# A change to a kernel

A Trainium2 kernel in raw Bass for eight cores. Each change is traced through the code before it is run; then its result is given, and at the end why.

## The inputs

From the reference program:

~~~python
kernel_name = 'mk_sandwich_d2_jaxref_1024_98ed29'
~~~

The reference program's inputs, by name, type and shape, before any split over the cores:

~~~text
L0_attn_x: float32 [16, 2048, 1024]
L0_attn_wq: float32 [1024, 256]
L0_attn_bq: float32 [256]
L0_attn_wqc: float32 [256, 896]
L0_attn_bqc: float32 [896]
L0_attn_wqr: float32 [1024, 128]
L0_attn_bqr: float32 [128]
L0_attn_wkv: float32 [1024, 256]
L0_attn_bkv: float32 [256]
L0_attn_wkr: float32 [1024, 128]
L0_attn_bkr: float32 [128]
L0_attn_wkc: float32 [256, 896]
L0_attn_bkc: float32 [896]
L0_attn_wv: float32 [256, 1024]
L0_attn_bv: float32 [1024]
L0_attn_wo: float32 [1024, 1024]
L0_attn_bo: float32 [1024]
L0_ffn_W_fc: float32 [4096, 1024]
L0_ffn_ln_w: float32 [4096]
L0_ffn_ln_b: float32 [4096]
L0_ffn_W_proj: float32 [1024, 4096]
L1_attn_w_qkv: float32 [1024, 3072]
L1_attn_w_out: float32 [1024, 1024]
L1_attn_b_out: float32 [1024]
L1_attn_mask_logits: float32 [33]
L1_ffn_q_node_w: float32 [15, 1024]
L1_ffn_q_node_b: float32 [15]
L1_ffn_q_w1: float32 [16, 1024, 64]
L1_ffn_q_b1: float32 [16, 64]
L1_ffn_q_w2: float32 [16, 64, 1024]
L1_ffn_q_b2: float32 [16, 1024]
L1_ffn_k_node_w: float32 [15, 1024]
L1_ffn_k_node_b: float32 [15]
L1_ffn_k_w1: float32 [16, 1024, 64]
L1_ffn_k_b1: float32 [16, 64]
L1_ffn_k_w2: float32 [16, 64, 1024]
L1_ffn_k_b2: float32 [16, 1024]
L1_ffn_v_node_w: float32 [15, 1024]
L1_ffn_v_node_b: float32 [15]
L1_ffn_v_w1: float32 [16, 1024, 64]
L1_ffn_v_b1: float32 [16, 64]
L1_ffn_v_w2: float32 [16, 64, 1024]
L1_ffn_v_b2: float32 [16, 1024]
~~~

## The kernel

This version passes the check below. Parts that the changes do not touch are left out, as marked.

~~~python
import math
import numpy as np
from contextlib import ExitStack
import concourse.bass as bass
import concourse.mybir as mybir
from concourse.bass_utils import run_bass_kernel_spmd
F32 = mybir.dt.float32
BF16 = mybir.dt.bfloat16
AF = mybir.ActivationFunctionType
ALU = mybir.AluOpType
AX = mybir.AxisListType
P = 128
S = 2048
D = 1024
NT = 16
NQB = 4
NSEQ = 2
# ... lines 18 to 22 left out
MXC = 112
XT_KB, K_KB, V_KB, Q_KB, WO_KB = 0, 32, 64, 97, 129
STG_KB, PT_KB, QZ_KB, POST_KB = 145, 153, 159, 179
TRI_KB, E16_KB, ONEROW_KB, MX_KB = 191, 191.25, 191.53125, 191.78125
EC_KB, SUM_KB, REC_KB, ROW_KB, G_KB, NW_KB = 192, 194, 196, 197, 199, 203
ONES_KB = 205.5
ARENA_KB = 206
class Queue:
# ... lines 31 to 36 left out
    def put(self, fn, after=(), signal=True, landing=None):
# ... lines 38 to 42 left out
        for name, tok in most.items():
# ... lines 44 to 56 left out
    def run(self, e):
        for fn, waits, inc in self.items:
            last = None
            if waits and self.attach and fn is not None:
# ... lines 61 to 85 left out
        self.idx = idx
        self.free = []
        self.ready = 0.0
class Side:
    def __init__(self):
        self.gens = []
    def add(self, gen):
        self.gens.append(gen)
    def step(self, n=1):
        for _ in range(n):
            for _ in range(len(self.gens)):
# ... lines 97 to 102 left out
                if waits is not True:
                    break
class Ctx:
    def __init__(self, nc, stack):
# ... lines 107 to 112 left out
        self.gp = Queue(sem("gp"), True)
        self.sp = Queue(sem("sp"), True)
        self.nland = 0
        self.arena = stack.enter_context(
            nc.sbuf_tensor("arena", [P, int(ARENA_KB * 512)], BF16))
# ... lines 118 to 121 left out
        self.bank = [Bank(i) for i in range(8)]
        self.side = Side()
# ... lines 124 to 130 left out
    def bf(self, kb, n, p0=0, p1=P):
        o = int(round(kb * 512))
        return self.arena[p0:p1, o:o + n]
    def f32(self, kb, n, p0=0, p1=P):
        o = int(round(kb * 512))
        return self.arena[p0:p1, o:o + 2 * n].bitcast(F32)
# ... lines 137 to 145 left out
    def ps(self, b, n=1):
        return self.pall[:, b * 512:(b + n) * 512]
    def psbf(self, b):
        return self.pall[:, b * 512:(b + 1) * 512].bitcast(BF16)
    def mm(self, out, lhsT, rhs, start, stop, after=(), signal=False):
        return self.pe.put(lambda e: e.matmul(out, lhsT, rhs, start=start, stop=stop),
                           after, signal)
    def tr(self, out, in_, ident, after=(), signal=False):
# ... lines 154 to 157 left out
    def activ(self, out, in_, func, bias=0.0, scale=1.0, after=()):
        return self.act.put(
            lambda e: e.activation(out, in_, func, bias=bias, scale=scale), after)
    def tt(self, q, out, a, b, op, after=()):
        return q.put(lambda e: e.tensor_tensor(out, a, b, op), after)
    def ts(self, q, out, a, s1, s2, op0, op1=None, after=(), accum=None):
        if op1 is None:
            return q.put(lambda e: e.tensor_scalar(out, a, s1, None, op0,
                                                   accum_out=accum), after)
        return q.put(lambda e: e.tensor_scalar(out, a, s1, s2, op0, op1,
                                               accum_out=accum), after)
    def stt(self, q, out, a, s, b, op0, op1, after=()):
        return q.put(lambda e: e.scalar_tensor_tensor(out, a, s, b, op0, op1), after)
    def copy(self, q, out, in_, after=()):
        return q.put(lambda e: e.tensor_copy(out, in_), after)
    def red(self, out, in_, op, after=(), absval=None):
        return self.dve.put(
            lambda e: e.tensor_reduce(out, in_, AX.X, op, apply_absolute_value=absval),
            after)
    def memset(self, q, ap, v, after=()):
        return q.put(lambda e: e.memset(ap, v), after)
    def dmat(self, out, in_, landing, after=()):
        return self.sp.put(lambda e: e.dma_start_transpose(out, in_), after,
                           landing=landing)
    def dma(self, out, in_, landing, after=(), q=None):
        return (q or self.sp).put(lambda e: e.dma_start(out=out, in_=in_), after,
                                  landing=landing)
    def tick(self, dt, ns=1, nb=0):
# ... lines 186 to 204 left out
    def take(self, n=1, first=False):
        while True:
            ready = [b for b in self.xpool if b.ready <= self.now]
            if len(ready) >= n and (first or not self.want):
                break
            self.want = self.want or first
            yield True
        if first:
            self.want = False
        ready.sort(key=lambda b: b.idx)
        got = ready[:n]
        for b in got:
            self.xpool.remove(b)
        return got
    def give(self, banks, tok, lag):
        for b in banks:
            b.free = [tok]
            b.ready = self.now + lag
            self.xpool.append(b)
def v3(ap, a, b):
    return ap.rearrange("p (a b) -> p a b", a=a)
def dims(ap, shape):
    return bass.AP(ap.tensor, ap.offset, [list(ap.ap[0])] + shape)
def host_prep(inp):
# ... lines 229 to 259 left out
    nb = np.zeros((80, 1), np.float32)
    for i, t in enumerate(("q", "k", "v")):
        nw[:, 32 * i:32 * i + 15] = np.asarray(inp[f"L1_ffn_{t}_node_w"]).T
        nb[32 * i:32 * i + 15, 0] = np.asarray(inp[f"L1_ffn_{t}_node_b"])
        nb[32 * i + 15, 0] = 1.0
# ... lines 265 to 268 left out
        b2 = np.zeros((MXC, 1024), np.float32)
# ... lines 270 to 272 left out
    d["l1f_nb"] = nb
    return d
def host_consts():
# ... lines 276 to 284 left out
    sn = np.sin(emb).T.copy()
# ... lines 286 to 306 left out
    mx = np.zeros((16, 16), np.float32)
    for leaf in range(16):
        mx[15, leaf] = -4.0
        cur = 0
        for lev in range(4):
            bit = (leaf >> (3 - lev)) & 1
            if bit:
                mx[cur, leaf] += 1.0
            else:
                mx[cur, leaf] -= 1.0
                mx[15, leaf] += 1.0
            cur = 2 * cur + 1 + bit
    mh = np.zeros((3, 80, 1024), np.float32)
    mxx = np.zeros((80, MXC), np.float32)
    mxx[15, 48:] = -4.0
    for i in range(3):
        mh[i, 32 * i:32 * i + 16] = np.repeat(mx, 64, axis=1) * BIG
        mxx[32 * i:32 * i + 16, 16 * i:16 * i + 16] = mx
    c["c_mh"] = mh
    c["c_mx"] = mxx
    return c
INPUTS = {
    "x_in": (NSEQ, S, D), "c_ident": (P, P), "c_cos": (P, S), "c_sin": (P, S),
    "c_tri": (P, P), "c_e16": (P, 142), "c_ec": (P, 1024), "c_dftc": (33, 128),
    "c_dfts": (33, 128), "c_dftk": (33, 1), "c_mh": (3, 80, 1024), "c_mx": (80, MXC),
# ... lines 332 to 340 left out
for _t in "qkv":
    INPUTS[f"l1f_{_t}_w1"] = (1024, 1024)
    INPUTS[f"l1f_{_t}_w2"] = (1024, 1024)
    INPUTS[f"l1f_{_t}_b1"] = (P, 8)
    INPUTS[f"l1f_{_t}_b2"] = (MXC, 1024)
CAST = ["l1f_v_w1", "l1f_v_w2", "l1f_k_w1", "l1f_k_w2",
        "l1f_q_w1", "l1f_q_w2"]
def declare(nc, k):
    d = {}
    for n, shape in INPUTS.items():
        d[n] = nc.dram_tensor(n, list(shape), F32, kind="ExternalInput").ap()
    inner = lambda n, shape, dt: nc.dram_tensor(n, shape, dt, kind="Internal").ap()
    d["z"] = inner("z_scr", [NSEQ, S, D], F32)
    d["wfc"] = inner("wfc_scr", [8, P, 8 * 512], BF16)
# ... lines 355 to 360 stand in the diff
    k.d = d
def emit_consts(k):
    d = k.d
    k.tri = k.bf(TRI_KB, 128)
    k.e16 = k.bf(E16_KB, 142)
    k.onerow = k.bf(ONEROW_KB, 128)
    k.mx = k.bf(MX_KB, MXC, 0, 80)
    k.ec = k.bf(EC_KB, 1024)
    k.rec = k.bf(REC_KB, 512)
    k.brow = k.bf(ROW_KB, 1024)
    k.ones = k.f32(ONES_KB, 128)
    k.onesb = dims(k.bf(ONES_KB, 256)[:, 1:2], [[2, 128]])
    k.i16 = k.col(16)
    k.epsneg = k.col(1)
    k.half = k.col(1)
    z = k.memset(k.gp, k.onerow, 0.0)
    t = [k.memset(k.gp, k.ones, 1.0), k.memset(k.gp, k.epsneg, -0.5),
         k.memset(k.gp, k.half, 0.5), k.memset(k.gp, k.rec, 0.0),
         k.memset(k.gp, k.brow, 0.0),
         k.memset(k.gp, k.onerow[0:1, :], 1.0, [z])]
    k.t_ones = t[-1]
    k.bias = {}
    for n in ("l0_bq", "l0_bkv", "l0_bqc", "l0_bkc", "l0_bqr", "l0_bkr",
              "l1f_q_b1", "l1f_k_b1", "l1f_v_b1", "l0f_lnw"):
        k.bias[n] = k.col(INPUTS[n][1])
    k.nb = k.col(1)[0:80, :]
    k.cnegs = [[k.col(1) for _ in range(NT)] for _ in range(NSEQ)]
    k.scr = [dict(st=k.col(12), ag=k.col(2), ve=k.col(1), rs=k.col(1)) for _ in range(NSCR)]
    k.nscr = 0
    k.xr = [k.f32(POST_KB + 4 * i, 1024) for i in range(2)]
    k.xrl = [k.landing() for _ in range(2)]
    k.xst = [k.landing() for _ in range(2)]
    k.xrfree = [[], []]
    k.xnb = [k.bf(POST_KB + 8 + 2 * i, 1024) for i in range(2)]
# ... lines 395 to 398 left out
    k.XT = v3(k.bf(XT_KB, 8 * S), 8, S)
    k.K = v3(k.bf(K_KB, 8 * S), 8, S)
    k.Q = v3(k.bf(Q_KB, 8 * S), 8, S)
    k.V = k.bf(V_KB, 16 * 1040)
    k.WO = v3(k.bf(WO_KB, 8 * 1024), 8, 1024)
# ... lines 404 to 406 left out
    k.zone = {}
    k.want = False
def emit_late_consts(k):
    d = k.d
    k.t_const = [k.dma(ap, d[n], k.landing()) for n, ap in k.bias.items()]
    k.t_const.append(k.dma(k.nb, d["l1f_nb"], k.landing()))
    k.t_i16 = k.dma(k.i16[0:16, :], d["c_ident"][0:16, 0:16], k.landing())
    k.t_ec = k.dma(k.ec, d["c_ec"], k.landing(), q=k.gp)
    k.t_tri = [k.dma(k.tri, d["c_tri"], k.landing(), q=k.gp),
               k.dma(k.e16, d["c_e16"], k.landing(), q=k.gp)]
    k.t_mx = k.dma(k.mx, d["c_mx"], k.landing(), q=k.gp)
def land(k, name):
    if name not in k.l:
        k.l[name] = k.landing()
    return k.l[name]
def tile_rows(t):
    return slice(t * P, (t + 1) * P)
def load_resid(k, src, t, after):
# ... lines 425 to 429 left out
    tok = k.dma(k.xr[i], src[tile_rows(t), :], k.xrl[i], [after, k.xrfree[i]])
    return i, tok
def emit_stats(k, halves, after, scale=None):
# ... lines 433 to 437 left out
    if scale is None:
        e_ = k.ts(k.dve, s["ve"], s["ag"][:, 1:2], EPS, None, ALU.add, after=c)
    else:
        f = k.ts(k.dve, s["ve"], s["ag"][:, 1:2], scale, scale, ALU.mult, ALU.mult,
                 after=c)
        e_ = k.ts(k.dve, s["ve"], s["ve"], EPS, None, ALU.add, after=f)
    r = k.tt(k.gp, s["rs"], s["ve"], k.epsneg, ALU.pow, after=[e_, k.t_ones])
    return s, c, r
def emit_norm_tile(k, src, src_tok, t, xt_free, xout, lo=None):
    s, c, r = emit_stats(k, (src[:, 0:512], src[:, 512:1024]), src_tok)
# ... lines 448 to 451 left out
    a = k.ts(k.dve, xnb, src, s["ag"][:, 0:1], s["rs"], ALU.subtract, ALU.mult,
             after=[c, r, k.xnbfree[j]])
    done = [a]
    if lo is not None:
        done.append(lo["emit"](src, s, xnb, a))
    yield
    w = k.dmat(k.XT[:, :, tile_rows(t)], xnb, k.xnbl[j], [a, xt_free])
    k.xnbfree[j] = [w]
    if lo is not None:
        lo["tr"](t)
    xout[t] = w
    return done
def emit_post(k, ps, ps_tok, banks_give, t, xi, x_tok, seq, xt_free, xout, lo=None):
# ... lines 465 to 468 left out
    a = k.stt(k.dve, z, ps, s["rs"], z, ALU.mult, ALU.add, after=[r, x_tok])
    banks_give(a)
    m = k.stt(k.dve, cn, s["ag"][:, 0:1], s["rs"], cn, ALU.mult, ALU.add, after=[c, r])
    st = k.dma(k.d["z"][seq][tile_rows(t), :], z, k.xst[xi], [a])
# ... lines 473 to 475 left out
    k.xrfree[xi] = [st] + done
# ... lines 477 to 480 left out
def emit_attention(k, tag, causal, bias_of, bias_tok, q_tok, k_tok, v_tok, finish, rate):
    pt = [v3(k.bf(PT_KB + 2 * i, 1024), 2, 512) for i in range(3)]
# ... lines 483 to 486 left out
    for qb in range(NQB):
# ... lines 488 to 502 left out
    def emit_s(i):
        qb, c, kt, off, last = steps[i]
# ... lines 505 to 514 left out
        src = v3(k.ps(s[0].idx, 2), 2, 512)[:, :, off:512]
        dst = pt[j][:, :, off:512]
# ... lines 517 to 525 left out
    def emit_pv(i):
        qb, c, kt, off, last = steps[i]
# ... lines 528 to 541 left out
        w1 = k.copy(k.dve, stg[par][:, 512:1024], k.ps(k.ob[1].idx), [tok, stg_free[par]])
# ... lines 543 to 567 left out
        n, qb, toks, evac = state["late"]
# ... lines 569 to 595 left out
def emit_finish_qb(k, qb, r, evac, w_tok, load_src, load_after, seq, xt_free, xout,
                   lo=None, after_tiles=None):
# ... lines 598 to 602 left out
        tok = k.mm(k.ps(b.idx), k.ec[:, c * 128:(c + 1) * 128], k.rec, True, True,
                   [r, b.free, k.t_ec, k.t_ones], True)
# ... lines 605 to 616 left out
        ps = k.ps(banks[0].idx, 2)
        ts_ = tile_rows(t)
        n = 0
        for half in range(2):
# ... lines 621 to 647 left out
        dict(wq=165, wkv=169, wqr=145, wkr=149, cos=153, sin=157, wqc=161, wv=175)]
def a_state(k, wstart):
    k.astate = {"w": {}, "xin": [None] * NT, "wstart": wstart}
def emit_a_weights(k, seq):
    d = k.d
    st = k.astate
    def wload(name, kb, kc, n, after=()):
        v = v3(k.bf(kb, kc * n), kc, n)
        tok = k.dma(v, d[name].rearrange("(c p) m -> p c m", p=P), land(k, name),
                    [st["wstart"], after], q=k.gp)
# ... lines 658 to 676 left out
def emit_a_start(k, seq, start):
    d = k.d
    st = k.astate
# ... lines 680 to 698 left out
    def tile(t):
        i = t % 4
        src = xs[i]
# ... lines 702 to 721 left out
def emit_block_a(k, seq, xout):
    d = k.d
    zone = k.zone
    if seq == 0:
# ... lines 726 to 729 left out
        first = emit_a_weights(k, 0)
# ... lines 731 to 741 left out
    ct, st = st_["cos"], st_["sin"]
# ... lines 743 to 757 left out
    for nq in range(NQB):
        while any(xin[t] is None for t in range(4 * nq, 4 * nq + 4)):
            k.idle()
        cs = slice(nq * 512, (nq + 1) * 512)
        xts = [xin[t] for t in range(4 * nq, 4 * nq + 4)]
        for name, bname, dst in (("l0_wqr", "l0_bqr", k.Q), ("l0_wkr", "l0_bkr", k.K)):
# ... lines 764 to 770 left out
            t1 = k.f32(V_KB + 4 * i, 512)
# ... lines 772 to 784 left out
        for name, bname, dst in (("l0_wq", "l0_bq", cq), ("l0_wkv", "l0_bkv", ckv)):
            wv_, wt = w[name]
            for oc in range(2):
                b, tok = group(lambda kc: wv_[:, kc, oc * 128:(oc + 1) * 128],
                               lambda kc: k.XT[:, kc, cs], 8, [xts, wt])
                a = k.activ(dst[:, oc, cs], k.ps(b.idx), AF.Gelu,
                            bias=k.bias[bname][:, oc:oc + 1],
# ... lines 792 to 809 left out
    def v_tile():
        t = len(vtoks)
        s = (k.bank[6], k.bank[7])
        ps = k.ps(6, 2)
        for half in range(2):
# ... lines 815 to 819 left out
        src = ps.rearrange("p (c h d) -> p c h d", c=8, h=2)
# ... lines 821 to 832 left out
    def norm_mms(c, dst, tok, first, last):
        i = state["nsq"] % 2
        state["nsq"] += 1
        sq = k.tt(k.dve, sqb[i], dst[:, c, :], dst[:, c, :], ALU.mult, [tok, sqfree[i]])
        def later():
            for nq in range(4):
                t_ = k.mm(k.ps(nq), k.e16[:, 14 - 2 * c:142 - 2 * c],
# ... lines 840 to 845 left out
    for idx, (wname, bname, src, dst, rb) in enumerate((
# ... lines 847 to 850 left out
        later = [norm_mms(7, dst, [tq[(rb, nq)] for nq in range(4)], True, False)]
        for c in range(7):
            for nq in range(NQB):
                cs = slice(nq * 512, (nq + 1) * 512)
                b, tok = group(lambda kc: wv_[:, kc, c * 128:(c + 1) * 128],
                               lambda kc: src[:, kc, cs], 2, [tq[(sb, nq)], wt])
                a = k.activ(dst[:, c, cs], k.ps(b.idx), AF.Gelu,
                            bias=k.bias[bname][:, c:c + 1],
# ... lines 859 to 867 left out
        t_ = later.pop(0)()
# ... lines 869 to 871 left out
    k2 = k.named("a_k2m", 1)[0:16, :]
# ... lines 873 to 878 left out
    tok = k.mm(k.ps(0)[:, 0:64], k.ones[0:16, :], pr16, True, True,
               [m3, k.t_ones, k.bank[0].free], True)
    nb32 = k.named("a_nb", 32)
    m4 = k.red(nb32, k.ps(0)[:, 0:64].rearrange("p (a b) -> p a b", b=2), ALU.max, [tok])
    k.bank[0].free = [m4]
    m5 = k.tt(k.gp, nb32, nb32, dims(k.half[:, 0:1], [[0, 32]]), ALU.pow, [m4])
    while len(vtoks) < NT:
        tok = v_tile()
# ... lines 887 to 898 left out
        k.xrfree[i] = list(sqfree)
# ... lines 900 to 924 left out
    tok = k.dma(k.f32(QZ_KB + 4 * j, 1024), quant_tile(k, m, i), land(k, f"q{j}"), fr[j])
    return j, tok
def emit_quant_sum(k, m):
    acc = k.named(f"qacc{m}", 32)
    jobs = [quant_load(k, m, 0), quant_load(k, m, 1)]
    yield from k.pause(3.0)
    for i in range(32):
        j, tok = jobs.pop(0)
# ... lines 933 to 938 left out
def emit_quant_thr(k, m):
    acc = k.named(f"qacc{m}", 32)
# ... lines 941 to 943 left out
    tok = k.mm(k.ps(b.idx)[:, 0:1], k.ones, acc[:, 0:1], True, True, [r, b.free, k.t_ones],
               True)
# ... lines 946 to 960 left out
def emit_quant_tiles(k):
    d = k.d
    zone = k.zone
    t1 = [k.bf(kb, 512) for kb in (QZ_KB + 12, QZ_KB + 13, NW_KB, NW_KB + 1)]
# ... lines 965 to 1016 left out
    for m in range(2):
        thr, tt_ = zone[f"thr{m}"]
        jobs = [quant_load(k, m, 0), quant_load(k, m, 1)]
        yield from k.pause(3.0)
        for i in range(32):
# ... lines 1022 to 1026 left out
            W = k.f32(QZ_KB + 4 * j, 1024)
# ... lines 1028 to 1057 left out
def emit_prep_wqf(k):
    d = k.d
    zone = k.zone
# ... lines 1061 to 1082 left out
    tok = k.mm(k.ps(bk.idx)[:, 0:64], tab[0:33, 3, :], tab[0:33, 1, 0:64], False, True,
               (), True)
# ... lines 1085 to 1100 left out
    for c in range(8):
        W = Ws[c % 2]
        ev = []
        for hh in range(2):
            (bk,) = yield from k.take()
            for q in range(4):
                dc_ = hh * 4 + q
                t_ = k.mm(k.ps(bk.idx)[:, q * 128:(q + 1) * 128],
# ... lines 1109 to 1133 left out
def emit_block_b(k, seq, xin, xout):
    d = k.d
    zone = k.zone
# ... lines 1137 to 1141 left out
    SQ = [k.bf(NW_KB + i, 512) for i in range(2)]
# ... lines 1143 to 1154 left out
    sq_free = [zone.get("qz_done", []), zone.get("qz_done", [])]
# ... lines 1156 to 1160 left out
    slots = [(k.bank[4], k.bank[5]), (k.bank[6], k.bank[7])]
    proj_last = []
    w2_toks = []
    def w2_load(i, after):
        w2_toks.append(k.dma(W2[:, 8 * i:8 * i + 8, :], d["w2"][:, 8 * i:8 * i + 8, :],
                             land(k, f"w2_{i}"), [after, zone["w2_st"]]))
    for i in range(2):
        w2_load(i, zone["vfree"])
    kfree = [k.last_qk]
    xt_last_mm = None
    for g in range(4):
        cs = slice(g * 512, (g + 1) * 512)
        while any(xin[t] is None for t in range(4 * g, 4 * g + 4)):
            k.idle()
        xts = [xin[t] for t in range(4 * g, 4 * g + 4)]
        for hc in range(32):
            n = g * 8 + hc // 4
            i = n % 2
            b = hb[hc % 3]
            for dc in range(8):
                tok = k.mm(k.ps(b.idx), WF[i][:, dc, (hc % 4) * 128:(hc % 4 + 1) * 128],
                           k.XT[:, dc, cs], dc == 0, dc == 7,
                           [xts, wf[i], b.free] if dc == 0 else (), dc == 7)
            if hc % 4 == 3:
# ... lines 1185 to 1187 left out
            a = k.activ(HG[:, hc, :], k.ps(b.idx), AF.Gelu,
                        after=[tok, proj_last, kfree])
            b.free = [a]
            j = hc % 2
            q = k.activ(SQ[j], HG[:, hc, :], AF.Square, after=[a, sq_free[j]])
            if hc == 0:
                s1 = k.copy(k.gp, S1, HG[:, hc, :], [a, hfree])
                s2 = k.copy(k.dve, S2, SQ[j], [q, hfree])
            else:
                s1 = k.tt(k.gp, S1, S1, HG[:, hc, :], ALU.add, [a, s1])
                s2 = k.tt(k.dve, S2, S2, SQ[j], ALU.add, [q, s2])
            sq_free[j] = [s2]
            k.tick(1.75, 3, 1)
            if hc == 31:
                k.drain()
            if len(w2_toks) == 2 and not k.side.gens:
                for i in range(2, 4):
                    w2_load(i, [zone["vfree"], zone["o"], zone["wo"]])
        xt_free = [tok]
        if g == 3:
            zone["t_wk"] = k.dma(v3(k.bf(QZ_KB, 8192), 8, 1024),
                                 d["l1_wk"].rearrange("(c p) m -> p c m", p=P),
                                 land(k, "c_wk"), xt_free, q=k.gp)
        if g == 0:
            lo = k.f32(147, 1024)
            bc = []
            for nm, ap, row in (("u", ubc, 0), ("v", vbc, 1), ("l", lo, 2)):
                for h in range(2):
                    src = d["uv"][32 * h + row:32 * h + row + 1, :]
                    src = bass.AP(src.tensor, src.offset, [[0, P], [1, 512]])
                    bc.append(k.dma(ap[:, h * 512:(h + 1) * 512], src,
                                    land(k, f"bc{nm}{h}"),
                                    [zone["uv_st"], zone["wo"], zone["stg"],
                                     zone["pt"]]))
            vt = k.tt(k.dve, vbc, vbc, lo, ALU.add, bc)
            ty_free = [[vt], [vt]]
        bk = k.bank[3]
# ... lines 1225 to 1227 left out
        for si, Sx in enumerate((S1, S2)):
            for t in range(4):
                tok = k.mm(k.ps(3)[:, si * 4 + t:si * 4 + t + 1],
                           Sx[:, t * 128:(t + 1) * 128], k.ones[:, 0:1], True, True,
                           [s1, s2, bk.free, k.t_ones] if si + t == 0 else (), si + t == 4)
        hfree = [tok]
        m = k.ts(k.dve, mu4, k.ps(3)[:, 0:4], -1.0 / 4096.0, None, ALU.mult, after=[tok])
        v_ = k.ts(k.dve, v4, k.ps(3)[:, 4:8], 1.0 / 4096.0, EPS, ALU.mult, ALU.add)
        q_ = k.tt(k.dve, r4, mu4, mu4, ALU.mult, [m])
        v_ = k.tt(k.dve, v4, v4, r4, ALU.subtract, [v_, q_])
        r_ = k.tt(k.gp, r4, v4, dims(k.epsneg, [[0, 4]]), ALU.pow, [v_])
        bk.free = [m, v_]
        k.xpool = [bk]
        if seq == 0 and g == 0:
            k.bg.add(emit_prep_wqf(k))
        for tl in range(4):
# ... lines 1244 to 1247 left out
            for hc in range(32):
                for half in range(2):
                    hs = slice(half * 512, (half + 1) * 512)
                    tok = k.mm(ps[:, hs], HG[:, hc, tl * 128:(tl + 1) * 128],
                               W2[:, hc, hs], hc == 0, hc == 31,
                               ([a, s[half].free] if hc == 0 else []) +
                               [w2_toks[hc // 8]], hc == 31 and half == 1)
                if hc % 4 == 3:
# ... lines 1256 to 1258 left out
            y1 = k.stt(k.dve, ty, ubc, mu4[:, tl:tl + 1], ps, ALU.mult, ALU.add,
                       [tok, m, bc, ty_free[t % 2]])
            s[0].free = [y1]
            s[1].free = [y1]
            y2 = k.stt(k.dve, ty, ty, r4[:, tl:tl + 1], vbc, ALU.mult, ALU.add, [y1, r_, vt])
            def post(t=t, ty=ty, y2=y2, xi=xi, x_tok=x_tok, xt_free=xt_free):
                def give(a_):
                    ty_free[t % 2] = [a_]
                yield from emit_post(k, ty, y2, give, t, xi, x_tok, seq, xt_free,
                                     xout)
            k.side.add(post())
    while k.bg.gens:
        k.tick(0.3, 0, 1)
# ... lines 1272 to 1281 stand in the diff
    pend = []
    WK = v3(k.bf(QZ_KB, 8192), 8, 1024)
    def wide(name):
        return d[name].rearrange("(c p) m -> p c m", p=P)
    t_wk = zone["t_wk"]
    WV = k.WO
    busy = [zone["b_hg"], zone["b_dve"]]
    t_bo = k.dma(k.brow[0:1, :], d["l1_bo"], k.l["brow"], busy, q=k.gp)
    nwf = v3(k.f32(Q_KB, 640), 8, 80)
    t_nw = k.dma(nwf, d["l1f_nw"].rearrange("(c p) m -> p c m", p=P), land(k, "nwf"), busy)
    nwh = v3(k.bf(NW_KB, 640), 8, 80)
    nwl = v3(k.bf(NW_KB + 1.25, 640), 8, 80)
    n1 = k.copy(k.dve, nwh, nwf, [t_nw, zone.get("c_nwfree", [])])
    n2 = k.tt(k.dve, nwl, nwf, nwh, ALU.subtract, [n1])
    ring = [k.bank[i] for i in (4, 5, 6, 7)]
# ... lines 1297 to 1299 left out
    nsq = 0
    later = []
    k2 = k.named("c_k2", 4)[0:16, :]
    reds = []
    for nq in range(NQB):
        cs = slice(nq * 512, (nq + 1) * 512)
        while any(xin[t] is None for t in range(4 * nq, 4 * nq + 4)):
            k.idle()
        xts = [xin[t] for t in range(4 * nq, 4 * nq + 4)]
        if nq == 1:
            t_wv = k.dma(WV, wide("l1_wv"), land(k, "c_wv"), busy, q=k.gp)
        nb = k.bank[nq % 3]
        for c in range(8):
            b = ring[nring % 4]
            nring += 1
            for dc in range(8):
                tok = k.mm(k.ps(b.idx), WK[:, dc, c * 128:(c + 1) * 128], k.XT[:, dc, cs],
                           dc == 0, dc == 7, [xts, t_wk, b.free] if dc == 0 else (),
                           dc == 7)
            a = k.activ(k.K[:, c, cs], k.ps(b.idx), AF.Identity, after=[tok, zone["b_hg"]])
            b.free = [a]
            i = nsq % 4
            nsq += 1
            sq = k.tt(k.gp if nsq % 2 else k.dve, sqb[i], k.K[:, c, cs], k.K[:, c, cs],
                      ALU.mult, [a, sqfree[i], busy])
            def nm(c=c, i=i, sq=sq, nb=nb, nq=nq):
                t_ = k.mm(k.ps(nb.idx), k.e16[:, 14 - 2 * c:142 - 2 * c], sqb[i],
                          c == 0, c == 7, [sq, k.t_tri, nb.free if c == 0 else []],
                          True)
                sqfree[i] = [t_]
                if c == 7:
                    r = k.red(k2[:, nq:nq + 1], k.ps(nb.idx)[0:16, :], ALU.max, [t_])
                    nb.free = [r]
                    reds.append(r)
            later.append(nm)
            if len(later) > 2:
                later.pop(0)()
# ... lines 1337 to 1340 left out
    wqs = [v3(k.bf(QZ_KB + 2 + 2 * i, 1024), 8, 128) for i in range(2)]
    wql = [land(k, "wq0"), land(k, "wq1")]
    wqfree = [[], []]
    q2 = [k.named(f"c_q2{i}", 1)[0:16, :] for i in range(2)]
    nbias = [k.named("a_nb", 32)[:, 8 * i:8 * i + 8] for i in range(2)]
    pr = [k.named("a_pr", 64)[:, 16 * i:16 * i + 16] for i in range(2)]
    qtok = {}
    btok = {}
    k2m = k.named("c_k2m", 1)[0:16, :]
    sq2 = [k.bf(QZ_KB + i, 512) for i in range(2)]
# ... lines 1351 to 1353 left out
    def emit_q(qb):
        cs = slice(qb * 512, (qb + 1) * 512)
        xts = [xin[t] for t in range(4 * qb, 4 * qb + 4)]
# ... lines 1357 to 1361 left out
        jobs = [wq_load(0), wq_load(1)]
        (nb,) = yield from k.take()
        nbfree = list(nb.free)
        lat = []
        toks = []
        for c in range(8):
            i, wt = jobs.pop(0)
            (b,) = yield from k.take()
            for dc in range(8):
                tok = k.mm(k.ps(b.idx), wqs[i][:, dc, :], k.XT[:, dc, cs], dc == 0,
                           dc == 7, [xts, wt, b.free] if dc == 0 else (), dc == 7)
                if dc in (1, 3, 5):
                    yield
            wqfree[i] = [tok]
            if c + 2 < 8:
                jobs.append(wq_load(c + 2))
            yield
            a = k.copy(k.dve, k.Q[:, c, cs], k.ps(b.idx), [tok, busy])
            k.give([b], a, 1.4)
            toks.append(a)
            sq = k.tt(k.gp, sq2[c % 2], k.Q[:, c, cs], k.Q[:, c, cs], ALU.mult,
                      [a, sq2free[c % 2], wk_done])
            def nm(c=c, sq=sq):
                t_ = k.mm(k.ps(nb.idx), k.e16[:, 14 - 2 * c:142 - 2 * c],
                          sq2[c % 2], c == 0, c == 7, [sq, nbfree if c == 0 else []], True)
                sq2free[c % 2] = [t_]
                return t_
            lat.append(nm)
            if len(lat) > 1:
                lat.pop(0)()
        xt_free[qb] = [tok]
        yield from k.pause(2.2)
        t_ = lat.pop(0)()
        zone["q_done"] = [t_]
        yield
        i = qb % 2
        r = k.red(q2[i], k.ps(nb.idx)[0:16, :], ALU.max, [t_])
        k.give([nb], r, 1.2)
        r = k.tt(k.dve, q2[i], q2[i], k2m, ALU.mult, [r, k2done])
        r = k.ts(k.dve, pr[i][0:16, :], k.i16[0:16, :], q2[i], None, ALU.mult, after=[r])
        yield from k.pause(1.5)
        (b,) = yield from k.take()
        t_ = k.mm(k.ps(b.idx)[:, 0:16], k.ones[0:16, :], pr[i][0:16, :], True, True,
                  [r, b.free], True)
        yield
        r = k.red(nbias[i], k.ps(b.idx)[:, 0:16].rearrange("p (a b) -> p a b", b=2),
                  ALU.max, [t_])
        k.give([b], r, 0.8)
        r = k.tt(k.gp, nbias[i], nbias[i], dims(k.half[:, 0:1], [[0, 8]]), ALU.pow, [r])
        yield from k.pause(1.5)
        btok[qb] = k.ts(k.dve, nbias[i], nbias[i], -0.125, None, ALU.mult, after=[r])
        qtok[qb] = toks
    while later:
        later.pop(0)()
    k2done = k.red(k2m, k2, ALU.max, reds)
    k.xpool = [k.bank[0], k.bank[1]]
    q0 = emit_q(0)
    vo = emit_vones(k, [busy])
    slots = [(k.bank[4], k.bank[5]), (k.bank[6], k.bank[7]), (k.bank[2], k.bank[3])]
    vts = []
    k.side.add(q0)
    for t in range(NT):
        s = slots[t % 3]
        ps = k.ps(s[0].idx, 2)
        for half in range(2):
            hs = slice(half * 512, (half + 1) * 512)
            for dc in range(8):
                tok = k.mm(ps[:, hs], k.XT[:, dc, tile_rows(t)], WV[:, dc, hs], dc == 0,
                           dc == 7, [t_wv, xin[t], s[half].free] if dc == 0 else (),
                           dc == 7)
            k.tick(2.1, 1 if t < 2 else 3)
        out = dims(k.V[:, t * 1040:t * 1040 + 1], [[130, 8], [66, 2], [1, 64]])
        a = k.activ(out, ps.rearrange("p (c h d) -> p c h d", c=8, h=2), AF.Identity,
# ... lines 1435 to 1439 left out
    t_wo = k.dma(k.WO, wide("l1_wo"), land(k, "c_wo"), wv_done, q=k.gp)
    if seq == 0:
        k.bg.add(emit_casts(k))
    k.xpool = [k.bank[6], k.bank[7]]
    k.bank[6].free = list(k.bank[6].free)
    xn32 = k.f32(QZ_KB + 6, 1024)
    lob = k.bf(QZ_KB + 10, 1024)
    XLT = v3(k.bf(QZ_KB + 12, 4096), 8, 512)
    G = k.bf(G_KB, S, 0, 80)
    fr = {"xn32": [wk_done], "lob": [wk_done], "xlt": [wk_done]}
    lot = {}
    def lo_emit(src, s, xnb, a):
        f = k.ts(k.dve, xn32, src, s["ag"][:, 0:1], s["rs"], ALU.subtract, ALU.mult,
                 after=[fr["xn32"]])
        g = k.tt(k.dve, lob, xn32, xnb, ALU.subtract, [f, a, fr["lob"]])
# ... lines 1455 to 1457 left out
    def lo_tr(t):
        w = k.dmat(XLT[:, :, (t % 4) * 128:(t % 4 + 1) * 128], lob, land(k, "lot"),
# ... lines 1460 to 1462 left out
    def route(qb):
        cs = slice(qb * 512, (qb + 1) * 512)
        (b,) = yield from k.take()
        ps = k.ps(b.idx)[0:80, :]
# ... lines 1467 to 1469 left out
        for wgt, src in ((nwh, None), (nwl, None), (nwh, XLT)):
            for dc in range(8):
                rhs = k.XT[:, dc, cs] if src is None else XLT[:, dc, :]
                tok = k.mm(ps, wgt[:, dc, :], rhs, n == 0, n == 23,
                           [need, n1, n2, b.free] if n == 0 else (), n == 23)
                n += 1
                if n % 2 == 0:
                    yield
        fr["xlt"] = [tok]
        zone["c_nwfree"] = [tok]
        yield
        g = k.ts(k.dve, G[:, cs], ps, k.nb, 0.0, ALU.add, ALU.is_ge, after=[tok])
        k.give([b], g, 1.2)
        zone["g_tok"][qb] = g
# ... lines 1484 to 1489 stand in the diff
                              route)
    k.zone["pt"] = [[n1, n2] for _ in range(3)]
    k.zone["stg"] = [[n1, n2], [n1, n2]]
    def qtokens(qb):
        while qb not in qtok:
            k.idle()
        return qtok[qb]
    def btokens(qb):
        while qb not in btok:
            k.idle()
        return btok[qb]
    k.side.add(emit_q(1))
    def q_then_finish(qb, r, evac):
# ... lines 1503 to 1510 stand in the diff
    emit_attention(k, "c", False,
                   lambda qb, c: nbias[qb % 2][:, c:c + 1], btokens, qtokens, k_tok, [a],
                   q_then_finish, lambda qb, i: (2 if qb and i % 4 == 0 else 1, 1))
    while k.bg.gens:
        k.tick(0.3, 0, 1)
def emit_block_d(k, seq, xin):
    d = k.d
    zone = k.zone
    W = {}
    def wload(f, i, a1, after):
        t1 = k.dma(a1, d[f"h_l1f_{f}_w{i}"], land(k, f"d_{f}{i}"),
                   [k.cast[f"l1f_{f}_w{i}"], after])
        W[(f, i)] = (a1, t1)
# ... lines 1524 to 1531 stand in the diff
        b2[f] = (ap, k.dma(ap, d[f"l1f_{f}_b2"], land(k, f"b2{f}"), after, q=k.gp))
# ... lines 1533 to 1541 stand in the diff
    lo = min(b.idx for b in k.ob)
    hring = [k.bank[0], k.bank[1]]
    oring = [k.bank[2], k.bank[3]] + k.ob
    gt = zone["g_tok"]
    k2 = k.named("d_k2", 4)
# ... lines 1547 to 1566 stand in the diff
        H = HM[i]
        cs = slice(g * 512, (g + 1) * 512)
        while gt[g] is None or any(xin[t] is None for t in range(4 * g, 4 * g + 4)):
            k.idle()
        xts = [xin[t] for t in range(4 * g, 4 * g + 4)]
# ... lines 1572 to 1615 stand in the diff
            st["no"] += 1
            ps = k.ps(b.idx)
            ws = slice(ds * 128, (ds + 1) * 128)
            k.mm(ps, ap[:, ws], SEL[g], True, False, [tb, toks, t2, b.free])
            for hc in range(8):
                tok = k.mm(ps, w2[:, hc, ws], H[:, hc, :], False, hc == 7, (), hc == 7)
            st["alt"] += 1
            if st["alt"] % 2:
                a = k.activ(dst[:, ds, cs], ps, AF.Identity, after=[tok, after])
            else:
                a = k.copy(k.dve, dst[:, ds, cs], ps, [tok, after])
            b.free = [a]
            res.append(a)
            j = st["nsq"] % 2
# ... lines 1630 to 1649 stand in the diff
        w2, t2 = W[("v", 2)]
        ap, tb = b2["v"]
        slots = [(k.bank[2], k.bank[3]), (k.bank[lo], k.bank[lo + 1])]
        for tl in range(4):
            t = 4 * g + tl
            s = slots[t % 2]
            ps = k.ps(s[0].idx, 2)
            tsl = slice(tl * 128, (tl + 1) * 128)
            for half in range(2):
                hs = slice(half * 512, (half + 1) * 512)
                k.mm(ps[:, hs], SEL[g][:, tsl], ap[:, hs], True, False,
                     [tb, toks, t2, s[half].free])
                for hc in range(8):
                    tok = k.mm(ps[:, hs], H[:, hc, tsl], w2[:, hc, hs], False, hc == 7, (),
                               hc == 7)
            if t % 2:
                a = k.activ(V[:, t, :], ps, AF.Identity, after=[tok, late])
            else:
                a = k.copy(k.dve, V[:, t, :], ps, [tok, late])
            k.tick(3.9, 6)
            rest_of_weights()
            s[0].free = [a]
            s[1].free = [a]
            outtok["v"].append(a)
        hm_free[i] = [tok]
        return tok
    jobs = [(f, g) for f in ("v", "k", "q") for g in range(4)]
# ... lines 1677 to 1706 stand in the diff
    psfree = [[qtok], [qtok]]
    sring = [k.bank[0], k.bank[1], k.bank[2], k.bank[3]]
    slots = [(k.bank[4], k.bank[5]), (k.bank[6], k.bank[7])]
    k.xpool = []
    ptok = {}
    sstate = {"n": 0}
    rec = [k.named("b_mu", 4), k.named("b_r", 4)]
    def scores(qb):
        i = qb % 2
        cs = slice(qb * 512, (qb + 1) * 512)
        acc = None
        toks = []
        for kt in range(16):
            b = sring[sstate["n"] % 4]
            sstate["n"] += 1
            for dc in range(8):
                tok = k.mm(k.ps(b.idx), k.K[:, dc, kt * 128:(kt + 1) * 128],
                           k.XT[:, dc, cs], dc == 0, dc == 7,
                           [outtok["k"], outtok["q"], b.free] if dc == 0 else (), dc == 7)
            e = k.activ(Pm[i][:, kt, :], k.ps(b.idx), AF.Exp, bias=nb4[:, qb:qb + 1],
                        scale=1.0 / 32.0, after=[tok, btok[qb], pfree[i]])
            b.free = [e]
            toks.append(e)
            if kt == 0:
                acc = k.copy(k.dve, PS[i], Pm[i][:, kt, :], [e, psfree[i]])
# ... lines 1732 to 1737 stand in the diff
        i = qb % 2
        toks, acc = ptok[qb]
        b = sring[sstate["n"] % 4]
        sstate["n"] += 1
        for tl in range(4):
            tok = k.mm(k.ps(b.idx)[:, tl:tl + 1], PS[i][:, tl * 128:(tl + 1) * 128],
                       k.ones[:, 0:1], True, True, [acc, b.free], tl == 3)
        psfree[i] = [tok]
        r = k.dve.put(lambda e: e.reciprocal(rec[i], k.ps(b.idx)[:, 0:4]),
                      [tok])
        b.free = [r]
        for tl in range(4):
            t = 4 * qb + tl
            s = slots[t % 2]
            ps = k.ps(s[0].idx, 2)
            xi, x_tok = k.main(load_resid(k, d["z"][seq], t, [k.zt[t]]))
            for kt in range(16):
                for half in range(2):
                    hs = slice(half * 512, (half + 1) * 512)
                    tok = k.mm(ps[:, hs], Pm[i][:, kt, tl * 128:(tl + 1) * 128],
                               V[:, kt, hs], kt == 0, kt == 15,
                               [toks, outtok["v"], s[half].free] if kt == 0 else (),
                               kt == 15 and half == 1)
                if kt % 4 == 3:
                    k.tick(2.1, 2)
            def post(t=t, ps=ps, s=s, tok=tok, xi=xi, x_tok=x_tok, rc=rec[i][:, tl:tl + 1],
# ... lines 1764 to 1769 left out
                a1 = k.tt(k.dve, sc["rs"], sc["rs"], rc, ALU.mult, [rr])
                a2 = k.stt(k.dve, z, ps, sc["rs"], z, ALU.mult, ALU.add, [a1, x_tok])
                s[0].free = [a2]
                s[1].free = [a2]
                a3 = k.stt(k.dve, sc["ve"], sc["ag"][:, 0:1], sc["rs"], cn, ALU.mult,
                           ALU.add, [a1, c])
                a4 = k.ts(k.dve, z, z, sc["ve"], None, ALU.subtract, after=[a2, a3])
                o = k.dma(d["y_out"][seq][tile_rows(t), :], z, k.xst[xi], [a4])
                k.xrfree[xi] = [o]
                k.xrbusy[xi] = False
                k.outs.append(o)
                zone["d_last"] = a4
                yield
            g = post()
            next(g)
            k.side.add(g)
# ... lines 1786 to 1792 stand in the diff
    scores(1)
    values(0)
    scores(2)
    values(1)
    send = scores(3)
    if seq + 1 < NSEQ:
        k.side.add(emit_a_start(k, seq + 1, [send]))
    values(2)
    end = values(3)
    while any(k.xrbusy):
        k.idle()
    zone["end"] = [end, zone["d_last"]]
def emit_all(k):
    emit_consts(k)
    for seq in range(NSEQ):
# ... lines 1808 to 1812 left out
    for q in (k.sp, k.gp):
        q.put(None, k.outs)
def build_program():
    nc = bass.Bass("TRN2", target_bir_lowering=False)
    with ExitStack() as stack:
# ... lines 1818 to 1821 left out
        block.gpsimd(lambda e: k.gp.run(e))
# ... lines 1823 to 1827 left out
def kernel(**inputs):
# ... lines 1829 to 1833 left out
    for c in range(NCORE):
        m = dict(prep)
        m["x_in"] = np.ascontiguousarray(x[2 * c:2 * c + 2])
        in_maps.append(m)
    res = run_bass_kernel_spmd(nc, in_maps, core_ids=list(range(NCORE)))
    return np.concatenate([r["y_out"] for r in res.results], axis=0).reshape(16, S, D)
~~~

## The check

Each version is built for the chip and then run in the instruction-level simulator with its race detector on. The run must end, and the outputs must be finite and agree with the reference within bounds. A version can fail by a data race, a semaphore race, a deadlock, NaN or inf, wrong values, a read of memory that it has not written, or a refusal by the build. The simulator fills memory that was never written with NaN and refuses most reads of bytes that still belong to an earlier tile. The race detector takes semaphore waits and drains, with what follows from them, as order. Queue order serves between TensorE's matmuls and transposes, except in the row-tile case below; on another engine it does not order a compute instruction's write after an earlier compute instruction's read, whatever the distance. It also counts as data races, when nothing orders them, two engines on one PSUM bank and 32-partition quadrant, reads included; two matmuls from different row tiles of one tiling mode into one bank and quadrant; and two Pool instructions in which different Q7 cores both read or both write the same 16 partitions, the cores being counted from each operand's start partition. A wait on an engine's compute instruction covers its earlier compute instructions. Most reads of SBUF or PSUM bytes last written under another tensor's name are refused, padding included.

## Change 1, to the kernel above

~~~diff
--- before.py
+++ after.py
@@ -355,6 +355,7 @@
     d["w2"] = inner("w2_scr", [P, 32, 1024], BF16)
     d["uv"] = inner("uv_scr", [64, 512], F32)
     d["wqf"] = inner("wqf_scr", [8, P, 1024], BF16)
+    d["sel"] = inner("sel_scr", [NSEQ, 4, 48, 512], BF16)
     for n in CAST:
         d["h_" + n] = inner("h_" + n, [P, 8, 1024], BF16)
     d["y_out"] = nc.dram_tensor("y_out", [NSEQ, S, D], F32, kind="ExternalOutput").ap()
@@ -1272,10 +1273,10 @@
     zone["b_xt_free"] = xt_free
     zone["b_hg"] = proj_last
     zone["b_dve"] = [y2, zone["wqf_done"]]
-MH_KB = dict(v=QZ_KB + 2, k=QZ_KB + 12, q=QZ_KB + 14)
-def load_mask(k, f, after):
-    return k.dma(k.bf(MH_KB[f], 1024, 0, 80), k.d["c_mh"]["qkv".index(f)],
-                 land(k, f"mh{f}"), after, q=k.gp)
+MH_KB = QZ_KB + 2
+SEL_KB = (QZ_KB + 4, QZ_KB + 5, 96, QZ_KB + 6)
+def load_mask(k, after):
+    return k.dma(k.bf(MH_KB, 1024, 0, 80), k.d["c_mh"][2], land(k, "mhv"), after, q=k.gp)
 def emit_block_c(k, seq, xin, xout):
     d = k.d
     zone = k.zone
@@ -1484,6 +1485,7 @@
         zone["xlt_done"] = tok
     lo = {"emit": lo_emit, "tr": lo_tr}
     zone["g_tok"] = [None] * NQB
+    zone["sel"] = [None] * NQB
     def finish(qb, r, evac):
         return emit_finish_qb(k, qb, r, evac, [t_wo, t_bo], d["z"][seq],
                               lambda t: k.zt[t], seq, [xt_free[qb], wv_done], xout, lo,
@@ -1503,8 +1505,18 @@
         if qb + 2 < NQB:
             yield from emit_q(qb + 2)
         if qb + 2 == 3:
-            zone["mhv"] = load_mask(k, "v", [zone["q_done"]])
+            zone["mhv"] = load_mask(k, [zone["q_done"]])
         yield from finish(qb, r, evac)
+        if qb == 2:
+            for g in range(2):
+                (b,) = yield from k.take()
+                tok = k.mm(k.ps(b.idx)[0:MXC, :], k.mx, G[:, g * 512:(g + 1) * 512], True,
+                           True, [k.t_mx, zone["g_tok"][g], b.free], True)
+                yield
+                zone["sel"][g] = k.ts(k.dve, k.bf(SEL_KB[g], 512, 0, MXC),
+                                      k.ps(b.idx)[0:MXC, :], -0.5, None, ALU.is_ge,
+                                      after=[tok, zone["q_done"]])
+                k.give([b], zone["sel"][g], 1.4)
         if qb == 1:
             zone["vw1"] = k.dma(k.Q[:, :, 0:1024], d["h_l1f_v_w1"], land(k, "d_v1"),
                                 [zone["o"], k.cast["l1f_v_w1"]])
@@ -1524,8 +1536,8 @@
     W[("v", 1)] = (k.Q[:, :, 0:1024], zone["vw1"])
     late = [zone["vfree"], zone["stg"], zone["pt"], zone["sum"], zone["q_done"]]
     wload("v", 2, v3(k.bf(48, 8192), 8, 1024), [k.last_qk])
-    mh = {f: k.bf(MH_KB[f], 1024, 0, 80) for f in "qkv"}
-    t_mh = {"v": zone["mhv"]}
+    mh = k.bf(MH_KB, 1024, 0, 80)
+    t_mh = zone["mhv"]
     b2 = {}
     def b2load(f, kb, after):
         ap = k.bf(kb, 1024, 0, MXC)
@@ -1533,9 +1545,18 @@
     b2load("v", SUM_KB, late)
     G = k.bf(G_KB, S, 0, 80)
     HM = [v3(k.bf(STG_KB + 8 * i, 4096), 8, 512) for i in range(2)]
-    hm_free = [[late], [late]]
-    SEL = [k.bf(kb, 512, 0, MXC) for kb in (QZ_KB + 4, QZ_KB + 5, 96, QZ_KB + 6)]
-    sel = [None] * 4
+    hm_free = [[late], [zone["vfree"], zone["pt"], zone["q_done"]]]
+    SEL = [k.bf(kb, 512, 0, MXC) for kb in SEL_KB]
+    sel = zone["sel"]
+    sel_st = [None] * 4
+    MS = [v3(k.bf(kb, 4096), 8, 512) for kb in (QZ_KB + 12, POST_KB)]
+    ms_tok = [None] * 2
+    ms_free = [[], []]
+    ACC = k.f32(QZ_KB + 7, 512)
+    ACCB = k.bf(POST_KB + 9, 512)
+    acc_free = []
+    accb_free = []
+    norms = []
     V = v3(k.bf(V_KB, 16 * 1024), 16, 1024)
     SQ = [k.bf(POST_KB + 8 + 2 * i, 512) for i in range(2)]
     sq_free = [[], []]
@@ -1547,20 +1568,28 @@
     q2 = k.named("d_q2", 4)
     kmx = k.named("d_kmx", 1)
     nb4 = k.named("d_nb", 4)
-    st = {"nh": 0, "no": 0, "ns": 0, "nsq": 0, "alt": 0}
+    st = {"nh": 0, "no": 0, "ns": 1, "nsq": 0, "alt": 0}
     outtok = {"q": [], "k": [], "v": []}
     btok = {}
     def rest_of_weights(force=False):
-        if "k" in t_mh or (k.side.gens and not force):
+        if ("k", 1) in W or (k.side.gens and not force):
             return
         k.drain()
         att = [late, zone["o"], zone["wo"], zone["rec"], zone["xlt_done"]]
         wload("k", 1, k.Q[:, :, 1024:2048], att)
         wload("k", 2, k.WO, att)
-        for f in "kq":
-            t_mh[f] = load_mask(k, f, att)
-        b2load("k", QZ_KB + 18, att)
         b2load("q", ROW_KB, att)
+    def mask_load(n):
+        f, g = jobs[n]
+        i = n % 2
+        src = d["sel"][seq][g]
+        ms_tok[i] = []
+        for h in range(2):
+            row = src[16 * "qkv".index(f) + h:16 * "qkv".index(f) + h + 1, :]
+            ms_tok[i].append(k.dma(
+                MS[i][64 * h:64 * h + 64],
+                bass.AP(row.tensor, row.offset, [[0, 64], [1024, 8], [1, 512]]),
+                land(k, f"ms{i}{h}"), [ms_free[i], sel_st[g]]))
     def hidden(f, g):
         i = st["ns"] % 2
         st["ns"] += 1
@@ -1572,44 +1601,54 @@
         w1, t1 = W[(f, 1)]
         b1 = k.bias[f"l1f_{f}_b1"]
         if f == "v":
-            b = hring[st["nh"] % 2]
-            st["nh"] += 1
-            tok = k.mm(k.ps(b.idx)[0:MXC, :], k.mx, G[:, cs], True, True,
-                       [k.t_mx, gt[g], b.free], True)
-            sel[g] = k.ts(k.dve, SEL[g], k.ps(b.idx)[0:MXC, :], -0.5, None, ALU.is_ge,
-                          after=[tok, late, zone["xlt_done"]])
-            b.free = [sel[g]]
+            if sel[g] is None:
+                b = hring[st["nh"] % 2]
+                st["nh"] += 1
+                tok = k.mm(k.ps(b.idx)[0:MXC, :], k.mx, G[:, cs], True, True,
+                           [k.t_mx, gt[g], b.free], True)
+                sel[g] = k.ts(k.dve, SEL[g], k.ps(b.idx)[0:MXC, :], -0.5, None, ALU.is_ge,
+                              after=[tok, late, zone["xlt_done"]])
+                b.free = [sel[g]]
+            sel_st[g] = k.dma(d["sel"][seq][g], SEL[g][0:48, :], land(k, f"sel{g}"), sel[g])
         toks = [sel[g]]
+        j = jobs.index((f, g)) % 2
         for hc in range(8):
             b = hring[st["nh"] % 2]
             st["nh"] += 1
             ps = k.ps(b.idx)
-            k.mm(ps, mh[f][:, hc * 128:(hc + 1) * 128], G[:, cs], True, False,
-                 [t_mh[f], gt[g], b.free])
+            if f == "v":
+                k.mm(ps, mh[:, hc * 128:(hc + 1) * 128], G[:, cs], True, False,
+                     [t_mh, gt[g], b.free])
             for dc in range(8):
-                tok = k.mm(ps, w1[:, dc, hc * 128:(hc + 1) * 128], k.XT[:, dc, cs], False,
-                           dc == 7, [t1, xts] if dc == 0 else (), dc == 7)
+                tok = k.mm(ps, w1[:, dc, hc * 128:(hc + 1) * 128], k.XT[:, dc, cs],
+                           f != "v" and dc == 0, dc == 7,
+                           [t1, xts, b.free] if dc == 0 else (), dc == 7)
             st["alt"] += 1
-            if st["alt"] % 2:
-                a = k.activ(H[:, hc, :], ps, AF.Relu, bias=b1[:, hc:hc + 1],
+            if f != "v":
+                r = k.activ(H[:, hc, :], ps, AF.Relu, bias=b1[:, hc:hc + 1],
+                            after=[tok, hm_free[i]])
+                a = k.tt(k.dve, H[:, hc, :], H[:, hc, :], MS[j][:, hc, :], ALU.mult,
+                         [r, ms_tok[j]])
+                ms_free[j] = [a]
+            elif st["alt"] % 2:
+                a = r = k.activ(H[:, hc, :], ps, AF.Relu, bias=b1[:, hc:hc + 1],
                             after=[tok, hm_free[i]])
             else:
-                a = k.ts(k.dve, H[:, hc, :], ps, b1[:, hc:hc + 1], 0.0, ALU.add, ALU.max,
-                         after=[tok, hm_free[i]])
-            b.free = [a]
+                a = r = k.ts(k.dve, H[:, hc, :], ps, b1[:, hc:hc + 1], 0.0, ALU.add,
+                             ALU.max, after=[tok, hm_free[i]])
+            b.free = [r]
             toks.append(a)
             k.tick(2.0, 3)
+            if hc == 2 and norms:
+                norms.pop(0)()
             rest_of_weights()
         return i, toks, tok
-    def out_fm(f, g, hd, dst, after, mx_dst):
+    def out_fm(f, g, hd, dst, after, mx_dst, then):
         i, toks, _ = hd
         H = HM[i]
         cs = slice(g * 512, (g + 1) * 512)
         w2, t2 = W[(f, 2)]
         ap, tb = b2[f]
-        nb = k.bank[11 - lo]
-        later = []
-        first = list(nb.free)
         res = []
         for ds in range(8):
             b = oring[st["no"] % 4]
@@ -1630,20 +1669,25 @@
             st["nsq"] += 1
             sq = k.tt(k.gp, SQ[j], dst[:, ds, cs], dst[:, ds, cs], ALU.mult,
                       [a, sq_free[j]])
-            def nm(ds=ds, j=j, sq=sq):
-                t_ = k.mm(k.ps(nb.idx), k.onesb, SQ[j], ds == 0, ds == 7,
-                          [sq, first, k.t_ones], True)
-                sq_free[j] = [t_]
-                return t_
-            later.append(nm)
-            if len(later) > 1:
-                later.pop(0)()
+            if ds == 0:
+                acc = k.copy(k.dve, ACC, SQ[j], [sq, acc_free])
+            else:
+                acc = k.tt(k.dve, ACC if ds < 7 else ACCB, ACC, SQ[j], ALU.add,
+                           [sq, acc] + (accb_free if ds == 7 else []))
+            sq_free[j] = [acc]
         hm_free[i] = [tok]
-        t_ = later.pop(0)()
-        r = k.red(mx_dst, k.ps(nb.idx), ALU.max, [t_])
-        nb.free = [r]
+        acc_free[:] = [acc]
+        def norm(acc=acc):
+            nb = k.bank[11 - lo]
+            t_ = k.mm(k.ps(nb.idx), k.onesb, ACCB, True, True, [acc, nb.free, k.t_ones],
+                      True)
+            accb_free[:] = [t_]
+            r = k.red(mx_dst, k.ps(nb.idx), ALU.max, [t_])
+            nb.free = [r]
+            then(r)
+        norms.append(norm)
         outtok[f] += res
-        return r, tok
+        return tok
     def out_v(g, hd):
         i, toks, _ = hd
         H = HM[i]
@@ -1677,30 +1721,41 @@
     hd = hidden(*jobs[0])
     vlast = None
     kr = []
+    def k_norm(r):
+        kr.append(r)
+        if len(kr) == 4:
+            st["kdone"] = k.red(kmx, k2, ALU.max, kr)
+    def q_norm(r, g):
+        r = k.tt(k.dve, q2[:, g:g + 1], q2[:, g:g + 1], kmx, ALU.mult, [r, st["kdone"]])
+        r = k.tt(k.gp, q2[:, g:g + 1], q2[:, g:g + 1], k.half, ALU.pow, [r])
+        btok[g] = k.ts(k.dve, nb4[:, g:g + 1], q2[:, g:g + 1], -1.0 / 32.0, None,
+                       ALU.mult, after=[r])
     for n in range(12):
         f, g = jobs[n]
         if n == 2:
+            vlast = out_v(g, hd)
             rest_of_weights(True)
+        if n >= 3 and n + 1 < 12:
+            if n == 3:
+                ms_free = [[zone["xlt_done"], hd[2]], [k.xrfree[0], k.xrfree[1]]]
+            mask_load(n + 1)
         nxt = hidden(*jobs[n + 1]) if n + 1 < 12 else None
+        if n == 2:
+            b2load("k", MH_KB, [nxt[2]])
         if n == 3:
             wload("q", 1, k.Q[:, :, 0:1024], [hd[2]])
         if n == 6:
             wload("q", 2, k.Q[:, :, 1024:2048], [nxt[2]])
-        if f == "v":
+        if f == "v" and n != 2:
             vlast = out_v(g, hd)
         elif f == "k":
-            r, ktok = out_fm("k", g, hd, k.K, [vlast], k2[:, g:g + 1])
-            kr.append(r)
-            if g == 3:
-                kdone = k.red(kmx, k2, ALU.max, kr)
-        else:
-            r, qtok = out_fm("q", g, hd, k.XT, [hd[2]], q2[:, g:g + 1])
-            r = k.tt(k.dve, q2[:, g:g + 1], q2[:, g:g + 1], kmx, ALU.mult, [r, kdone])
-            r = k.tt(k.gp, q2[:, g:g + 1], q2[:, g:g + 1], k.half, ALU.pow, [r])
-            btok[g] = k.ts(k.dve, nb4[:, g:g + 1], q2[:, g:g + 1], -1.0 / 32.0, None,
-                           ALU.mult, after=[r])
-        hlast = hd[2]
+            ktok = out_fm("k", g, hd, k.K, [vlast], k2[:, g:g + 1], k_norm)
+        elif f == "q":
+            qtok = out_fm("q", g, hd, k.XT, [hd[2]], q2[:, g:g + 1],
+                          lambda r, g=g: q_norm(r, g))
         hd = nxt
+    for i in range(2):
+        k.xrfree[i] = list(k.xrfree[i]) + [ms_free]
     Pm = [v3(k.bf(113 + 16 * i, 8192), 16, 512) for i in range(2)]
     pfree = [[qtok], [qtok]]
     PS = [k.f32(QZ_KB + 16 + 2 * i, 512) for i in range(2)]
@@ -1732,6 +1787,8 @@
             else:
                 acc = k.tt(k.dve, PS[i], PS[i], Pm[i][:, kt, :], ALU.add, [e, acc])
             k.tick(2.1, 1)
+            if norms:
+                norms.pop(0)()
         ptok[qb] = (toks, acc)
         return tok
     def values(qb):
@@ -1786,7 +1843,7 @@
         pfree[i] = [tok]
         return tok
     if seq + 1 < NSEQ:
-        a_state(k, [qtok])
+        a_state(k, [qtok, acc_free])
         for _ in emit_a_weights(k, seq + 1):
             pass
     scores(0)
~~~

### Trace

1. The hunks, in the diff's order.
- `d["sel"]`: new DRAM scratch `[NSEQ, 4, 48, 512]`.
- `MH_KB`, `SEL_KB`, `load_mask`: one mask (for v) at QZ+2; SEL at QZ+4, QZ+5, 96 and QZ+6.
- Block C: `zone["sel"]`; for qb 2, SEL 0 and 1 are made early in a pool bank.
- Block D setup: MS at QZ+12 and POST+0, ACC at QZ+7, ACCB at POST+9, a `norms` list, `ns` starting at 1.
- `mask_load`, `hidden`: the k and q mask becomes a DVE multiply by MS.
- `out_fm`: squares are summed in ACC by DVE; one deferred matmul `norm` reads ACCB.
- Main loop: v tile 3 goes first, `b2load("k", MH_KB)` moves, `xrfree` is extended.
- `scores`: pops `norms`. `a_state`: also waits on `acc_free`.

2. Are the MS rows the right leaves? Row `16 * "qkv".index(f) + h`, with step 1024 over eight counts, visits rows h, h+2, ..., h+14 of that function. Hidden unit hc*128+p belongs to leaf 2*hc + p//64, because `np.repeat(mx, 64, axis=1)` gives 64 units a leaf. For q, h=1, hc=7 the row is 15; for k, 16+15 = 31. The 48 stored rows cover q, k and v. Each DMA fills 64 partitions × 8 × 512, which matches `MS[i][64*h:64*h+64]`.

3. Is the DRAM scratch written before it is read? `sel_st[g]` is set in `hidden("v", g)`, for g = 0..3. The first `mask_load` is at n = 3, for job 4 = (k, 0), after job 3's `hidden` was emitted. It waits on `sel_st[g]`, a full DMA completion, which the Trainium skill's DMA page requires between dependent DMAs. Closed.

4. Do MS slots alternate safely? Job 4 uses slot 0, job 5 slot 1, job 6 slot 0. In `hidden`, `j = jobs.index((f, g)) % 2` agrees. `mask_load(6)` at n = 5 waits on `ms_free[0]`, the last multiply of job 4, and that multiply waited on the previous landing, so the landing semaphores are also reused in order. MS[0], 171 to 179 KB, first waits on `xlt_done`; MS[1], 179 to 187, waits on `xrfree`.

5. Does early SEL in block C hit `wqs[1]`, at QZ+4 to QZ+6? The last user is `emit_q(3)`, run inside `q_then_finish(1)`, which ends by setting `zone["q_done"]`. The early `ts` waits on that PE token, and a wait on it covers the earlier PE reads of `wqs`. The pool bank passes through `take` and `give`. The internals of `Side.step` are left out; on the printed lines this closes.

6. Does `b2load("k", MH_KB, [nxt[2]])` overwrite a live mask? At n = 2, `nxt` is `hidden("v", 3)`, whose last PE token follows every `mh` read on that queue. It closes there.

7. Operands: the multiply is bf16 SBUF by bf16 SBUF into H on DVE; ACC is fp32 in SBUF with SQ in bf16; `onesb` and ACCB are bf16 for PE. Pool touches only SBUF. ACC, 166 to 168 KB, lies past SEL[3], which ends at 166. ACCB, POST+9 to POST+10, lies between SQ[0] (POST+8 to 9) and SQ[1] (POST+10 to 11). All legal and disjoint.

8. Is ACCB protected between one job's norm matmul and the next job's final add? The write is `acc = k.tt(k.dve, ACC if ds < 7 else ACCB, ACC, SQ[j], ALU.add, [sq, acc] + (accb_free if ds == 7 else []))`. The read is in `norm`: `k.mm(k.ps(nb.idx), k.onesb, ACCB, True, True, [acc, nb.free, k.t_ones], True)`, which only on being emitted sets `accb_free[:] = [t_]`. So the protection needs norm n emitted before the `ds == 7` add of `out_fm(n+1)`.
- First trip: n = 4 appends norm 4. At n = 5, `hidden(6)` pops it at hc == 2, before `out_fm(5)`. Ordered.
- Middle: norm 7 is appended at n = 7 and popped in `hidden(9)` at n = 8, before `out_fm(8)`. Ordered.
- Late: at n = 10, `hidden(11)` pops norm 9, so `accb_free` holds norm 9's token. Then `out_fm(10)` writes ACCB and appends norm 10.
- Last: at n = 11, `nxt` is None, so no `hidden` runs and nothing is popped. `out_fm(11)` writes ACCB at ds = 7 waiting only on norm 9's token, its own square and ACC. Norm 10 has not been emitted.

9. Where does norm 10 then stand? It is popped in `scores(0)` after kt = 0. Its matmul waits on job 10's `acc`, and on `nb.free`, the reduction of norm 9. Neither comes after job 11's ACCB write. Do preceding PE waits cover that write? The kt = 0 matmul waits on `outtok["q"]`, which holds the evacuations `a` of job 11. Job 11's last `a` (ds = 7) precedes its Pool square, and the square precedes the DVE write of ACCB, so waiting on `a`, on either engine, stops short of the write. Waiting on `toks` reaches `hidden(11)`, and waiting on bank frees at most job 11's evacuation at ds = 3, earlier still.

10. Can the reverse order hold, with the write waiting for the read? The write's waits are all on instructions emitted before norm 10, so it cannot. The DVE write of ACCB for job 11 and the PE read of ACCB for norm 10 are therefore unordered. If the write lands first, as is likely, norm 10 also takes job 11's sums; that only alters a softmax shift for query block 2.

11. Remaining places, briefly. PS at QZ+16 overlaps MS[0], but `qtok` follows job 11's multiplies, which cover job 10's on DVE. `xrfree` gains `ms_free` for MS[1]. `a_state` gains `acc_free`. Norm 11 waits on its own `acc`. `btok[2]` and `btok[3]` are set by pops at kt = 0 and 1 of `scores(0)`, before `scores(2)` looks them up, so no missing key.

12. Weighing: masks, early SEL and buffer reuse close. The deferred norm loses its ordering on the last pass of the loop, in each sequence, because the pop depends on a `hidden` that no longer runs. It is present on every schedule and precedes the outputs. The forecast is a data race on ACCB between DVE and TensorE.

Verdict before the run: it fails with a data race (chance of passing: 6 in 100).

### Result

The version failed with a data race.

~~~text
RaceCondition: Single-core race (core 0)
WRITE(arena) without proper synchronization with prior op READ(arena) which is PE instruction #9292, but this WRITE is only synchronized with PE instructions through #9283.
Prior Instruction I-15869 :  PE Matmult out=[dt.float32@pall_set+2560:[[4096, 128], [1, 512]]] in=[dt.bfloat16@arena_set+96256:[[105472, 128], [1, 512]], dt.bfloat16@arena_set+105217:[[105472, 128], [2, 128]]] start_tensor_calc=True stop_tensor_calc=True tile_size=(128, 128) tile_position=(0, 0)  update:S[pe]++1
Current Instruction I-31567 : DVE TensorTensor wait:S[dve]>=1835 out=[dt.bfloat16@arena_set+96256:[[105472, 128], [1, 512]]] in=[dt.float32@arena_set+42496:[[52736, 128], [1, 512]], dt.bfloat16@arena_set+96768:[[105472, 128], [1, 512]]] op=AluOpType.add  update:S[dve]++1
~~~

## Trying a fix

Steps 8 to 10 found this fault. PE #9292 is norm 10 reading ACCB at element 96256 (188 KB); I-31567 is job 11's final add. #9283 fits job 11's last output matmul: eight kt = 0 matmuls, then the norm. Norm 10 must be emitted before `out_fm(11)`, so that `accb_free` holds its token.

~~~diff
--- before.py
+++ after.py
@@ -1747,4 +1747,6 @@
         if n == 6:
             wload("q", 2, k.Q[:, :, 1024:2048], [nxt[2]])
+        if nxt is None:
+            norms.pop(0)()
         if f == "v" and n != 2:
             vlast = out_v(g, hd)
~~~

At n = 11 the list holds exactly norm 10, so the pop is valid and the ds = 7 write waits for its read of ACCB. Norm 10 waits only on job 10's sums and norm 9's reduction, both queued earlier, so no deadlock follows. Norm 11 still runs in `scores(0)`. The remaining risk is a hidden fault in later lines: the reuse of MS[1] or ACCB by the next sequence, whose code is partly left out. Chance of passing: 87 in 100.

The patched version passed the check.

The run confirms that the race is gone and that no other fault reaches the check; the patched version was not run on a chip. The patch cures the fault. It gives up norm 10's delay: its matmul now precedes job 11's output matmuls on the queue.

"must be emitted before `out_fm(11)`" is too strict: any place before the `ds == 7` add serves. "Norm 10 waits only on" two things omits `k.t_ones`.

## Why change 1 failed

The rule comes from the check's message: a write on another engine must be ordered after the earlier read, here by a wait that covers it. A recorded token can give that wait only if the read is emitted before the write.

Before the change, `out_fm` emitted its last `nm` before it returned, so `sq_free[j]` was current for the next job.

A chip has the hazard too: the Trainium skill's architecture page says that engines synchronize only through semaphores. Norm 10 could take job 11's sums for block 2's shift.

The trace in hindsight. Steps 8 and 9 decided it, and the message confirms the buffer and the pair.

Step 10, "If the write lands first, as is likely": the message gives the norm's READ as the prior op and the add as the current one, so the simulator met the read first. Step 5, "which ends by setting `zone["q_done"]`": `emit_q` sets it midway, before the reductions, `btok` and `qtok`; the wait on that PE token still closes the question. Step 1, "v tile 3 goes first": at n = 2 the early `out_v` takes g = 2.

Step 5 also leaned on the left-out `Side.step`. The patched version's pass settles the other doubts, for the simulator only. One detail of step 11 changes there: `btok[2]` is set at n = 11 and `btok[3]` at kt = 0 of `scores(0)`.

To carry over. When a single buffer is freed by a deferred instruction that a later loop trip emits, run the last trip by hand: check that the deferred read is emitted, and its token recorded, before the next write of that buffer.
